# A change to a kernel

A Trainium2 kernel in raw Bass. Each change is traced through the code before it is run; then its result is given, and at the end why.

## The inputs

From the reference program:

~~~python
kernel_name = 'mk_lm_tower_d2_tok_ids1024_r4_b1ab86'
~~~

The reference program's inputs, by name, type and shape:

~~~text
x: int32 [2, 1024]
L0_tok_emb_weight: float32 [50257, 256]
L0_tok_lora_A: float32 [16, 50257]
L0_tok_lora_B: float32 [256, 16]
L0_attn_wq: float32 [256, 256]
L0_attn_bq: float32 [256]
L0_attn_wk: float32 [256, 256]
L0_attn_bk: float32 [256]
L0_attn_wv: float32 [256, 256]
L0_attn_bv: float32 [256]
L0_attn_wo: float32 [256, 256]
L0_attn_bo: float32 [256]
L0_attn_wi1: float32 [128, 256]
L0_attn_bi1: float32 [128]
L0_attn_wi2: float32 [1, 128]
L0_attn_bi2: float32 [1]
L0_ffn_gate_w: float32 [8, 256]
L0_ffn_expert_bias: float32 [8]
L0_ffn_w_up: float32 [8, 352, 256]
L0_ffn_w_down: float32 [8, 256, 352]
L0_ffn_shared_w_up: float32 [352, 256]
L0_ffn_shared_w_down: float32 [256, 352]
L1_attn_wq_lat: float32 [256, 64]
L1_attn_wk_lat: float32 [256, 64]
L1_attn_wv_lat: float32 [256, 64]
L1_attn_wq_heads: float32 [64, 256]
L1_attn_wk_heads: float32 [64, 256]
L1_attn_wv_heads: float32 [64, 256]
L1_attn_w_proj: float32 [256, 256]
L1_attn_b_proj: float32 [256]
L1_ffn_expert_sel: float32 [32, 256]
L1_ffn_keys: float32 [32, 256, 128]
L1_ffn_values: float32 [32, 128, 256]
~~~

## The kernel

This version passes the check below. Parts that the changes do not touch are left out, as marked.

~~~python
from contextlib import ExitStack
import concourse.bass as bass
from concourse import mybir
from concourse.bass import ds
F32 = mybir.dt.float32
F32R = mybir.dt.float32r
BF16 = mybir.dt.bfloat16
I32 = mybir.dt.int32
U32 = mybir.dt.uint32
ALU = mybir.AluOpType
ACT = mybir.ActivationFunctionType
AX = mybir.AxisListType
P = 128
B, S, D = 2, 1024, 256
N = B * S
NT = N // P
KD = D // P
QW = 512
NQ = N // QW
TQ = QW // P
R = 16
H, HD = 16, 16
G4 = 4
NU = B * H // G4
# ... lines 25 to 27 left out
QROWS = 96
E0, HID = 8, 352
HCH = [(c, min(P, HID - c)) for c in range(0, HID, P)]
# ... lines 31 to 36 left out
NXG, NY, NW, NYG = 4, 3, 3, 3
TOP0 = 2
SLOTS0 = (S * TOP0 // P + E0) * P
NQ0 = SLOTS0 // (2 * P)
# ... lines 41 to 43 left out
NPS = 4
# ... lines 45 to 48 left out
class Plan:
    def __init__(self, layer):
        self.layer = layer
        self.chunk = CK if layer == 0 else P
        self.nch = len(KCH) if layer == 0 else S // P
        if layer == 0:
            self.exps = [(qh, c, n, 0, QW) for qh in range(2) for c, (_, n) in enumerate(KCH)]
            self.maxes = [(qt, 0, TOPK, h, 1) for qt in range(S // P) for h in range(G4)]
            self.ahead = 7
        else:
            self.exps = []
            for qh, order in enumerate(((0, 3, 2, 1), (0, 7, 6, 5, 4, 3, 2, 1))):
                for c in order:
                    first = max(0, c * P - qh * QW)
                    self.exps.append((qh, c, P, first, QW - first))
            self.maxes = []
            for qt in range(S // P):
                for k0 in range(0, (qt + 1) * P, QW):
                    w = min(QW, (qt + 1) * P - k0)
                    per = min(G4, QW // w)
                    self.maxes += [(qt, k0, w, h, per) for h in range(0, G4, per)]
            self.ahead = 8
        self.ne, self.nm = len(self.exps), len(self.maxes)
        self.first = [min(g for g, e in enumerate(self.exps) if e[0] == qh) for qh in range(2)]
        self.last = [max(g for g, e in enumerate(self.exps) if e[0] == qh) for qh in range(2)]
        self.cuts = [g for g, e in enumerate(self.exps) if layer == 1 and e[1] * P >= e[0] * QW]
    def sequence(self):
        span = 3 * self.ne
        maxima = sorted([((v - 1) * span - self.ahead + i * span / self.nm, ("max", v, i))
                         for v in range(1, NU) for i in range(self.nm)] +
                        [(v * span - self.ahead + 1.5, ("maxrow", v)) for v in range(1, NU)])
        seq = [("max", 0, i) for i in range(self.nm)]
        early = [m for at, m in maxima if at < 0]
        seq += early[:2] + [("maxrow", 0)] + early[2:]
        for u in range(NU):
            for g in range(self.ne):
                rest = [("values", u, g - 1)] if g else [("values", u - 1, self.ne - 1)] if u else []
                if g == 1 and u:
                    rest.append(("turn", u - 1, 1))
                if g == self.last[0] + 2:
                    rest.append(("turn", u, 0))
                for k, part in enumerate(([("scores", u, g, 0)], [("scores", u, g, 1)], rest)):
                    slot = span * u + 3 * g + k
                    seq += part + [m for at, m in maxima if slot <= at < slot + 1]
        return seq + [("values", NU - 1, self.ne - 1), ("turn", NU - 1, 1)]
RINGED = ("max", "maxrow", "turn", "xot", "xpr", "xtr", "xgate", "xrank", "xeid",
          "sup", "sdn", "pt", "pu", "pd", "ytr", "lat", "pc", "vv", "fmax")
RING, WIDE = (4, 5, 7), (4, 5, 7, 0, 1, 2, 3, 6)
# ... lines 97 to 105 left out
def shared_steps(c):
    return [("sup", c, m) for m in range(len(HCH))] + [("sdn", c, half) for half in range(2)]
def pair_steps(qq):
    out = [("pt", *divmod(qq + 2, NQ0))] if qq + 2 < B * NQ0 else []
    if 0 <= qq + 1 < B * NQ0:
        out += [("pu", *divmod(qq + 1, NQ0), part) for part in range(2)]
    return out + ([("pd", *divmod(qq, NQ0))] if qq >= 0 else [])
def latent_steps(c):
    return [("ytr", c, k) for k in range(KD)] + [("lat", c, 0), ("lat", c, 1)] + \
        [("pc", 4 * c + i) for i in range(4)] + [("vv", c, 0), ("vv", c, 1)]
def norm_steps(b):
    return [("ystat", b, c, half) for c in range(2) for half in range(2)] + [("ysd", b)] + \
        [("ynorm", b, c, half) for c in range(2) for half in range(2)]
def middle():
    p1 = project_steps(1)
    at = [p1.index(x) for x in (("xpr", 1, 0, 0), ("xstat", 1, 0, 0), ("xstat", 1, 1, 0), ("xnorm", 1, 0, 0))]
    norms, columns = [x for x in p1[at[3]:] if x[0] == "xnorm"], [x for x in p1[at[3]:] if x[0] != "xnorm"]
    r0, r1 = route_steps(0), route_steps(1)
    shared, lat = [shared_steps(c) for c in range(NQ)], [latent_steps(c) for c in range(NQ)]
    up = len(HCH)
    out = [("left",)] + p1[:at[0]] + r0[:4] + p1[at[0]:at[0] + 1] + r0[4:6] + [("xrow", 0)] + p1[at[0] + 1:at[2]] + r0[6:]
    out += p1[at[2]:at[3]] + norms + shared[0][:up] + [("pw", q) for q in range(2)] + shared[1][:up] + shared[0][up:]
    out += columns + r1[:4] + shared[1][up:]
    for qq in range(-2, B * NQ0):
        out += pair_steps(qq)
        if qq == -2:
            out += r1[4:5]
        elif qq == -1:
# ... lines 134 to 152 stand in the diff
        out.append(s)
        out += seq[at + i * gap:at + (i + 1) * gap]
    return out + seq[at + len(steps) * gap:]
class Steps:
    def __init__(self, plan, parts):
        self.plan, self.all, self.where, self.count = plan, [], {}, {}
        k = 0
        for ring, seq in parts:
            cursor = 0
            for s in seq:
                at = None
                if s[0] in RINGED:
                    bank = ring[cursor % len(ring)]
                    cursor += 1
                    at = (k, bank, self.count.get(bank, 0))
                    self.count[bank] = at[2] + 1
                    k += 1
                self.all.append((*s, at))
                self.where[s] = at
    def bank_uses(self, step):
        _, bank, use = self.where[step]
        return bank, use + 1
    def last_maxes(self, v, kind, nm):
        last = {}
        for i in range(nm):
            bank, n = self.bank_uses(("max", v, i) if kind == "max" else (kind, i))
            last[bank] = n
        return last.items()
def lm_tower(nc, ids, table, loraB, wq, wk, wv, wo, wi1, wi2, bq, bk, bv, bo, bi1, bi2,
# ... lines 182 to 184 left out
    with ExitStack() as ctx:
        def sb(name, shape, dt=F32):
            return ctx.enter_context(nc.sbuf_tensor(name, shape, dt))
        def sem(name):
            return ctx.enter_context(nc.semaphore(name))
# ... lines 190 to 193 left out
        oN = sb("oN", [P, 8, NU, G4, HD])
        with ExitStack() as early:
            vaug = early.enter_context(nc.sbuf_tensor("vaug", [P, NU, 8, G4, 32], F32))
            arena = early.enter_context(nc.sbuf_tensor("arena", [P, 16384], F32))
        wbig = sb("wbig", [P, E1, 2 * D])
        tail = sb("tail", [P, 8192])
        ks = sb("ks", [P, 3, G4, S], BF16)
        qs = arena[:, 0:6144].bitcast(BF16).rearrange("p (a h t) -> p a h t", a=3, h=G4)
        pT = arena[:, 6144:10240].rearrange("p (a h t) -> p a h t", a=2, h=G4)
        oc = arena[:, 10240:11264].rearrange("p (a t) -> p a t", a=2)
        vst = arena[:, 11264:14336].rearrange("p (a c j r) -> p a c j r", a=3, c=8, j=G4)
        rows = arena[:, 0:NT * (D + R)].rearrange("p (t d) -> p t d", t=NT)
        aT = arena[0:R, 8192:8192 + N]
        oN_flat = oN[:].rearrange("p t u j r -> p (t u j r)")
        hi = oN_flat[:, 0:1024].rearrange("p (a t) -> p a t", a=2)
        sel = oN_flat[:, 1024:1024 + 8 * TOPK].rearrange("p (t k) -> p t k", t=8)
        xcT = oN_flat[:, 3480:3480 + KD * TOPK].rearrange("p (k n) -> p k n", k=KD)
        junk = qs[:, 2, :, :]
        junk_eq = arena[:, 13312:13824].bitcast(BF16).rearrange("p (b n) -> p b n", n=P)
        qf = arena[:, 6144:8192].rearrange("p (a t) -> p a t", a=NPS)
        rem = arena[:, 8192:10240].rearrange("p (a t) -> p a t", a=NPS)
        parts = arena[:, 10240:13312].bitcast(BF16).rearrange("p (a s t) -> p a s t", a=NPS, s=3)
        row = arena[:, 13824:15872].rearrange("p (b n) -> p b n", b=B)
# ... lines 217 to 225 stand in the diff
        hr0 = arena[:, 11456:12224].bitcast(BF16).rearrange("p (a m t) -> p a m t", a=2, m=3)
        hq0 = arena[:, 12224:12992].bitcast(BF16).rearrange("p (a m t) -> p a m t", a=2, m=3)
        xn_flat = xn[:].rearrange("p t d -> p (t d)")
        wpair = [w.bitcast(BF16).rearrange("p (i n) -> p i n", i=2) for w in
                 (arena[:, 13312:13312 + WCAT], arena[:, 13312 + WCAT:13312 + 2 * WCAT], xn_flat[:, 0:WCAT])]
        xg0 = oN_flat[:, 0:1024].bitcast(BF16).rearrange("p (a i d) -> p a i d", a=NXG, i=2)
        yg0 = oN_flat[:, 1792:3840].bitcast(BF16).rearrange("p (a k d) -> p a k d", a=8, k=TOP0)
        y0 = oN_flat[:, 1024:1792].bitcast(BF16).rearrange("p (a i d) -> p a i d", a=NY, i=2)
        xgT = tail[:, 0:1024].rearrange("p (a i k t) -> p a i k t", a=2, i=2, k=KD)
        hT = tail[:, 1024:1536].rearrange("p (a i t) -> p a i t", a=2, i=2)
        yb = tail[:, 1536:1536 + NY * 512].rearrange("p (a i d) -> p a i d", a=NY, i=2)
        wbuf = tail[:, 3072:3072 + NW * 1024].rearrange("p (a i n) -> p a i n", a=NW, i=2)
        ksf = ks[:].rearrange("p a h t -> p (a h t)").bitcast(F32)
        xg = ksf[:, 0:512 * NXG].rearrange("p (a i d) -> p a i d", a=NXG, i=2)
        xT_flat = xT[:].rearrange("p k n -> p (k n)")
        xTr = xT_flat[:, 0:2048].rearrange("p (k n) -> p k n", k=KD)
        slotted = xT_flat[:, 2048:3072].rearrange("p (t k e) -> p t k e", k=TOP1, e=E1)
        ger = xT_flat[:, 2048:2304].rearrange("p (t e) -> p t e", e=E1)
# ... lines 244 to 248 left out
        oTb = arena[:, 14336:16384].rearrange("p (a k t) -> p a k t", a=2, k=KD)
# ... lines 250 to 274 left out
        before = sb("before", [P, P])
# ... lines 276 to 282 left out
        impc = sb("impc", [P, B, 8])
# ... lines 284 to 326 left out
        qd = nc.dram_tensor("q_parts", [3, B, D, S], BF16, kind="Internal").ap()
        kd = nc.dram_tensor("k_parts", [3, B, D, S], BF16, kind="Internal").ap()
        xs_d = [nc.dram_tensor(f"sorted_x{g}", [n, D], F32, kind="Internal").ap() for g, n in enumerate(SLOTS)]
        w0_d = nc.dram_tensor("expert0_weights", [P, E0 * WCAT], BF16, kind="Internal").ap()
        xs0_d = [nc.dram_tensor(f"sorted0_x{b}", [SLOTS0, D], BF16, kind="Internal").ap() for b in range(B)]
        ys0_d = [nc.dram_tensor(f"sorted0_y{b}", [SLOTS0, D], BF16, kind="Internal").ap() for b in range(B)]
        ys_d = [nc.dram_tensor(f"sorted_y{g}", [n, D], F32, kind="Internal").ap() for g, n in enumerate(SLOTS)]
        ids_in, table_in = sem("ids_in"), [sem(f"rows_in{c}") for c in range(NQ)]
        w_emb, w_l0, w_l0b, w_proj_in, w_l1 = sem("w_emb"), sem("w_l0"), sem("w_l0b"), sem("w_proj_in"), sem("w_l1")
        w_moe, w_moeb, w0_cast = sem("w_moe"), sem("w_moeb"), sem("expert0_weights_cast")
        consts, ones_in = sem("consts"), sem("ones_ready")
# ... lines 338 to 347 left out
        pc_mm, pc_f, pc_12, pc_3 = sem("piece_mm"), sem("piece_f"), sem("piece_12"), sem("piece_3")
        pc_r = sem("piece_rest")
        pc_out = [sem(f"piece_out{a}") for a in range(NPS)]
# ... lines 351 to 359 left out
        mx_mm = [sem(f"ring_step{l}") for l in range(2)]
# ... lines 361 to 368 left out
        clear0, xrow_in, sc0_out = sem("sorted0_rows_cleared"), [sem(f"scaled_rows{k}") for k in range(TOP0)], [sem(f"rows0_scattered{b}") for b in range(B)]
        xg0_in = [sem(f"pair0_rows_in{a}") for a in range(NXG)]
        hs_f, hs_in, hr_in, hq_in = sem("shared_relu"), sem("shared_square"), sem("pair0_relu"), sem("pair0_square")
        y0_in, w0_in, y0_out = sem("pair0_result"), sem("pair0_weights"), [sem(f"pair0_stored{a}") for a in range(NY)]
# ... lines 373 to 381 left out
        PLANS = [Plan(0), Plan(1)]
        seq1 = PLANS[1].sequence()
        seq1 = [s for s in seq1 if s[:2] != ("max", 0)]
        seq1 = weave(seq1, seq1.index(("scores", NU - 1, 0, 0)), 1, project_steps(0) + route_steps(0))
        seq0 = PLANS[0].sequence()
        seq0 = weave(seq0, seq0.index(("scores", NU - 1, 0, 0)), 1, project_steps(0))
        STEPS = [Steps(PLANS[0], [(RING, seq0), (WIDE, middle())]),
                 Steps(PLANS[1], [(RING, seq1), (WIDE, [("left",)] + project_steps(1)), ((0, 1), route_steps(1))])]
        NPC0 = 12
# ... lines 391 to 399 left out
        def _(sp):
# ... lines 401 to 412 left out
            for i, w in enumerate((wq_lat, wk_lat, wv_lat, wv_lat)):
                sp.dma_start(wl_sb[:, :, i, :], kparts(w)).then_inc(w_l1, 16)
            for i, (w, r) in enumerate(((wq_heads, 0), (wk_heads, LAT), (wv_heads, 0))):
# ... lines 416 to 419 left out
            def store_pieces(first, n, where, base):
                for s in range(first, first + n):
                    sp.wait_ge(pc_3, s + 1)
                    sp.wait_ge(pc_12, s + 1)
                    dst, b, cg, c0, w = where(s - base)
                    sp.dma_start(dst[:, b, cg * P:(cg + 1) * P, c0:c0 + w].rearrange("s p t -> p s t"),
                                 parts[:, s % NPS, :, 0:w]).then_inc(pc_out[s % NPS], 16)
            def load(layer, u, a):
                nk = TOPK if layer == 0 else S
                for src, dst, sel_, w in ((qd, qs, QPART, S), (kd, ks, KPART, nk)):
                    for r, part in enumerate(sel_):
# ... lines 431 to 434 left out
            def load_group(u, r):
                for src, dst, sel_ in ((qd, qs, QPART), (kd, ks, KPART)):
                    rows_ = src[sel_[r]].rearrange("b (g j r) t -> (b g) r j t", g=G4, j=G4)
                    sp.dma_start(dst[16 * r:16 * r + 16, u, :, :], rows_[u]).then_inc(qk_in[1][u], 16)
            def pieces_stored(n):
                for a in range(NPS):
                    sp.wait_ge(pc_out[a], 16 * ((n - a + NPS - 1) // NPS))
# ... lines 442 to 452 left out
            def attention_dma(layer):
                steps = STEPS[layer]
                def mrow(u):
                    bank, n = steps.bank_uses(("maxrow", u))
                    sp.wait_ge(mx_free[layer][bank], n)
                    sp.dma_start(qs[QROWS:QROWS + 1, u % 3, :, :].rearrange("o h (q j) -> o (h q) j", j=P),
# ... lines 459 to 461 left out
                for v in range(2, NU):
# ... lines 463 to 467 left out
                mrow(NU - 1)
            def q0(i):
                b, i = divmod(i, 6)
                return (qd, b, i // 2, (i % 2) * QW, QW) if i < 4 else (kd, b, i - 4, 0, TOPK)
            store_pieces(0, NPC0 // B, q0, 0)
            first_loads(NPC0 // B)
            store_pieces(NPC0 // B, NPC0 // B, q0, 0)
            pieces_stored(NPC0)
# ... lines 476 to 478 left out
            for b in range(B):
# ... lines 480 to 483 left out
            sp.dma_start(shu_sb[:, :, :], kparts(sh_up)).then_inc(w_moe, 16)
            for m, (c, n) in enumerate(HCH):
                sp.dma_start(shd_sb[0:n, m, :], sh_down[c:c + n, :]).then_inc(w_moe, 16)
# ... lines 487 to 491 left out
            def load_pair0(b, q):
                qq = NQ0 * b + q
                if q == 0:
                    sp.wait_ge(sc0_out[b], 16 * NROW)
                if qq >= NXG:
                    b_, q_ = divmod(qq - NXG, NQ0)
                    sp.wait_ge(mx_mm[0], STEPS[0].where[("pt", b_, q_)][0] + 1)
                sp.dma_start(xg0[:, qq % NXG, :, :],
                             xs0_d[b][2 * P * q:2 * P * (q + 1), :].rearrange("(i p) d -> p i d", p=P))\
                  .then_inc(xg0_in[qq % NXG], 16)
            def store_pair0(b, q):
                qq = NQ0 * b + q
                sp.wait_ge(y0_in, qq + 1)
                sp.dma_start(ys0_d[b][2 * P * q:2 * P * (q + 1), :].rearrange("(i p) d -> p i d", p=P),
                             y0[:, qq % NY, :, :]).then_inc(y0_out[qq % NY], 16)
            bank, n = STEPS[0].bank_uses(("xot", 1, 1, KD - 1))
            sp.wait_ge(mx_free[0][bank], n)
            for qq in range(NXG):
                load_pair0(0, qq)
            for qq in range(B * NQ0):
                if qq + NXG < B * NQ0:
                    load_pair0(*divmod(qq + NXG, NQ0))
                store_pair0(*divmod(qq, NQ0))
            def q1(i):
# ... lines 516 to 529 stand in the diff
            sp.wait_ge(act_left, 5)
            for i in range(8):
                e = slice(i * E1 // 8, (i + 1) * E1 // 8)
                sp.dma_start(wbig[:, e, :], e_w[:, e, :]).then_inc(wbig_in, 16)
            def load_pair(q):
                g, j = PAIRS[q]
                if j == 0:
                    sp.wait_ge(sc_out[g], 16 * TOP1 * GROUPS[g][1])
                if q >= NXG:
                    sp.wait_ge(x_turned, q - NXG + 1)
                sp.dma_start(xg[:, q % NXG, :, :],
                             xs_d[g][2 * P * j:2 * P * (j + 1), :].rearrange("(i p) d -> p i d", p=P))\
                  .then_inc(xg_in[q % NXG], 16)
            def store_pair(q):
                g, j = PAIRS[q]
                sp.wait_ge(y_in, q + 1)
                sp.dma_start(ys_d[g][2 * P * j:2 * P * (j + 1), :].rearrange("(i p) d -> p i d", p=P),
                             yb[:, q % NY, :, :]).then_inc(y_out[q % NY], 16)
            for q in range(NXG):
# ... lines 549 to 564 left out
        def _(pool):
# ... lines 566 to 591 left out
            def add_bias(first, bias):
                for c in range(NQ):
# ... lines 594 to 597 left out
            def third_part(s, w):
                a = s % NPS
                pool.wait_ge(pc_12, s + 1)
                if s >= NPS:
                    pool.wait_ge(pc_out[a], 16 * (s // NPS))
                nc.gpsimd.tensor_tensor(parts[:, a, 2, 0:w], rem[:, a, 0:w], parts[:, a, 1, 0:w],
                                        ALU.subtract).then_inc(pc_3, 1)
            def second_part(s, w):
                a = s % NPS
                pool.wait_ge(pc_f, s + 1)
                if s >= NPS:
                    pool.wait_ge(pc_out[a], 16 * (s // NPS))
                link(nc.gpsimd.tensor_tensor(rem[:, a, 0:w], qf[:, a, 0:w], parts[:, a, 0, 0:w], ALU.subtract))
                nc.gpsimd.tensor_copy(parts[:, a, 1, 0:w], rem[:, a, 0:w]).then_inc(pc_12, 1)
            def attention_pool(layer):
                plan = PLANS[layer]
                ne, nch, keys, cuts = plan.ne, plan.nch, plan.chunk, plan.cuts
                def stage_values(u):
                    if u >= 2:
                        pool.wait_ge(p_free[layer], ne * (u - 2) + 2)
                    nc.gpsimd.tensor_copy(vst[0:keys, u % 3, 0:nch, :, :], vaug[0:keys, u, 0:nch, :, :])\
# ... lines 619 to 642 left out
                for what, *i, _ in STEPS[layer].all:
                    if what == "values":
# ... lines 645 to 647 left out
                        if g == 0 and u < NU - 1:
# ... lines 649 to 658 left out
            nc.gpsimd.memset(vaug[:], 1.0).then_inc(ones_in, 1)
            pool.wait_ge(ones_in, 1)
            nc.gpsimd.memset(ks[QROWS:QROWS + 1, :, :, :], -1.0).then_inc(ones_in, 1)
            pool.wait_ge(ones_in, 2)
            for s in range(NPC0):
                w = QW if s % 6 < 4 else TOPK
                second_part(s, w)
                third_part(s, w)
            nc.gpsimd.dma_start(w0_d, w_cat).then_inc(w0_cast, 16)
            for a in range(NPS):
                pool.wait_ge(pc_out[a], 16 * NPC0 // NPS)
# ... lines 670 to 678 left out
            def gather0(t):
                b = t // 8
                if t % 8 == 0:
                    for a in range(NY):
                        pool.wait_ge(y0_out[a], 16 * len(range(a, NQ0 * (b + 1), NY)))
                if t >= 8:
                    pool.wait_ge(comb0, t - 7)
                for k in range(TOP0):
                    nc.gpsimd.indirect_dma_start(
                        yg0[:, t % 8, k, :], None, ys0_d[b],
                        bass.IndirectOffsetOnAxis(posu[:, t, k:k + 1].bitcast(U32), 0))\
                      .then_inc(yg_in[t % 8], 16)
            def batch_bias(b):
                pool.wait_ge(x_norm[1], 4 * b + 4)
                for c in (2 * b, 2 * b + 1):
                    hc = h[:, c * TQ:(c + 1) * TQ, :]
                    nc.gpsimd.tensor_tensor(hc, hc, bp_sb[:].unsqueeze(1).broadcast_to([P, TQ, D]), ALU.add)\
                      .then_inc(biased, 1)
            pool.wait_ge(clear0, 16 * B)
            scatter0(0)
            scatter0(1)
            bank, n = STEPS[0].bank_uses(("xot", 1, 1, KD - 1))
            pool.wait_ge(mx_free[0][bank], n)
# ... lines 702 to 718 stand in the diff
            def gather(g):
                t0, n = GROUPS[g]
                for a in range(NY):
                    pool.wait_ge(y_out[a], 16 * len(range(a, GFIRST[g + 1], NY)))
                for t in range(t0, t0 + n):
                    if t >= NYG:
                        pool.wait_ge(combined, t - NYG + 1)
                    for k in range(TOP1):
                        nc.gpsimd.indirect_dma_start(
                            yg[:, t % NYG, k, :], None, ys_d[g],
                            bass.IndirectOffsetOnAxis(posu[:, t, k:k + 1].bitcast(U32), 0))\
                          .then_inc(yg_in[t % NYG], 16)
            for b in range(B):
                for t in range(8):
                    for k in range(TOP1):
                        scatter(b, t, k)
            bank, n = STEPS[1].bank_uses(("xot", 1, 1, KD - 1))
            pool.wait_ge(mx_free[1][bank], n)
# ... lines 737 to 739 left out
        def _(dve):
# ... lines 741 to 755 left out
            def normalize(i, c):
                dve.wait_ge(sd_in, 4 * i + c + 1)
                link(nc.vector.reciprocal(rstd[:], sd[:]))
                for t in range(TQ):
                    ins = nc.vector.tensor_scalar(xn[:, c * TQ + t, :], h[:, c * TQ + t, :], mv[:, t, 0:1],
                                                  rstd[:, t:t + 1], ALU.subtract, ALU.mult)
# ... lines 762 to 764 left out
            def attention_dve(layer):
                steps = STEPS[layer]
                free = mx_free[layer]
                def max_step(v, i, k, bank, of=layer):
                    nm = PLANS[of].nm
# ... lines 770 to 777 left out
                    if i < nm - 1:
                        return
                    for b, n in steps.last_maxes(v, "max" if of == layer else "fmax", nm):
# ... lines 781 to 800 left out
                def add_product(b, c, half, k, bank):
                    t0 = 8 * b + 4 * c + 2 * half
# ... lines 803 to 807 left out
                def statistics_of(i, b, c, half):
                    t0 = 4 * c + 2 * half
                    if i == 1:
                        dve.wait_ge(comb0, 8 * b + t0 + 2)
                    else:
                        bank, n = steps.bank_uses(("xpr", b, c, half))
# ... lines 814 to 818 left out
                def normalize_of(i, b, c, half):
                    if c == 0 and half == 0:
                        if i == 1:
                            dve.wait_ge(mx_mm[0], steps.where[("pd", B - 1, NQ0 - 1)][0] + 1)
                        dve.wait_ge(x_sd[i], b + 1)
                        link(nc.vector.reciprocal(rstd8, sd8))
                    for t in range(4 * c + 2 * half, 4 * c + 2 * half + 2):
                        ins = nc.vector.tensor_scalar(xn[:, 8 * b + t, :], h[:, 8 * b + t, :], mv8[:, t, 0:1],
                                                      rstd8[:, t:t + 1], ALU.subtract, ALU.mult)
# ... lines 828 to 866 left out
                def scan_ranks(b, k, bank):
                    hops = (1, 2, 4) if layer == 0 else (1, 2, 4, 8, 16)
                    last = r_scan[:, 1, :]
# ... lines 870 to 875 left out
                    for i, s in enumerate(hops):
                        x, y = r_scan[:, i % 2, :], r_scan[:, (i + 1) % 2, :]
                        link(nc.vector.tensor_tensor(y[:, 16:done], x[:, 16:done], x[:, 16 - s:done - s], ALU.add))
                    nc.vector.tensor_scalar(r_over[:, :, 0], last[:, 16:done], pidx, None, ALU.is_le, ALU.add,
                                            accum_out=eidc[:, b:b + 1]).then_inc(eidc_in[layer], 1)
                    nc.vector.scalar_tensor_tensor(r_base, last[:, 15:done - 1].unsqueeze(1).broadcast_to([P, 8, E]),
# ... lines 882 to 894 left out
                def shared_square(c, m, k, bank):
                    n = HCH[m][1]
                    dve.wait_ge(hs_f, 3 * c + m + 1)
                    x = hs[c % 2][0:n, m, :]
                    nc.vector.tensor_tensor(x, x, x, ALU.mult).then_inc(hs_in, 1)
                def shared_add(c, half, k, bank):
                    hc = h[:, 4 * c + 2 * half:4 * c + 2 * half + 2, :]
# ... lines 902 to 904 left out
                def pair_square(b, q, part):
                    qq = NQ0 * b + q
# ... lines 907 to 913 left out
                def pair_weights0(b, q):
                    qq = NQ0 * b + q
# ... lines 916 to 922 left out
                    if qq >= NW0:
                        b_, q_ = divmod(qq - NW0, NQ0)
                        dve.wait_ge(mx_mm[0], steps.where[("pd", b_, q_)][0] + 1)
                    for i in range(2):
                        e = dve.value_load(eidi[0:1, b, 2 * q + i:2 * q + i + 1], min_val=0, max_val=E0 - 1)
                        ins = nc.vector.tensor_copy(wpair[qq % NW0][:, i:i + 1, :], wcat[:, ds(e, 1), :])
                    ins.then_inc(w0_in, 1)
                def rows_by_gate(b):
                    if b:
                        dve.wait_ge(sc0_out[b - 1], 16 * NROW)
                    for t in range(8):
                        nc.vector.tensor_scalar(xrow[:, TOP0 * t, :], xn[:, 8 * b + t, :], gk0[:, 8 * b + t, 0:1], None,
                                                ALU.mult).then_inc(xrow_in[0], 1)
                def combine0(b, i):
                    t = 8 * b + i
                    bank, n = steps.bank_uses(("sdn", t // 4, (t // 2) % 2))
                    dve.wait_ge(free[bank], n)
                    dve.wait_ge(yg_in[t % 8], 16 * TOP0 * (t // 8 + 1))
                    link(nc.vector.tensor_tensor(h[:, t, :], yg0[:, t % 8, 0, :], h[:, t, :], ALU.add))
                    nc.vector.tensor_tensor(h[:, t, :], yg0[:, t % 8, 1, :], h[:, t, :], ALU.add).then_inc(comb0, 1)
# ... lines 943 to 952 stand in the diff
                    for t in range(2):
                        ins = nc.vector.tensor_copy(
                            vaug[:, 4 * (n // 8):4 * (n // 8) + 4, n % 8 + t, :, 0:HD],
                            ps[:, bank, t * D:(t + 1) * D].rearrange("p (g j r) -> p g j r", g=G4, j=G4))
                    ins.then_inc(v_in, 1)
                    dve.wait_ge(v_in, 6 + 2 * c + half + 1)
                    dve.sem_inc(free[bank], 1)
                nc.vector.memset(r_scan[:, :, 0:16], 0.0)
                for what, *i, at in steps.all:
                    if what == "max":
                        max_step(*i, *at[:2])
                    elif what == "fmax":
                        max_step(0, *i, *at[:2], 1)
                    elif what == "maxrow":
                        max_row(*i, *at[:2])
                    elif what == "turn":
                        norm(*i, *at[:2])
                    elif what == "left":
                        bank, n = steps.bank_uses(("turn", NU - 1, 1))
                        dve.wait_ge(free[bank], n)
                        dve.sem_inc(dve_left, 1)
# ... lines 974 to 981 left out
                    elif what == "sdn":
# ... lines 983 to 987 left out
                    elif what == "pt" and i[0] * NQ0 + i[1] >= 2:
# ... lines 989 to 991 left out
                    elif what == "comb":
# ... lines 993 to 1009 left out
            for c in range(NQ):
                dve.wait_ge(table_in[c], 16 * TQ)
                dve.wait_ge(prod, c + 1)
                for half in range(2):
                    t0 = c * TQ + 2 * half
                    ins = nc.vector.scalar_tensor_tensor(
                        h[:, t0:t0 + 2, :], quad_banks(c)[:, 2 * half:2 * half + 2, :], 2.0,
# ... lines 1017 to 1026 left out
            for b in range(B):
# ... lines 1028 to 1059 left out
            dve.wait_ge(ones_in, 1)
            for b in range(B):
                for c, (_, n) in enumerate(KCH):
                    dve.wait_ge(v_mm, 3 * b + c + 1)
                    nc.vector.tensor_tensor(
                        vaug[0:n, 4 * b:4 * b + 4, c, :, 0:HD],
# ... lines 1066 to 1071 left out
            def pair_weights(q):
                g, j = PAIRS[q]
                if j == 0:
                    bank, n = STEPS[1].bank_uses(("xeid", g))
# ... lines 1076 to 1084 left out
            def combine(t):
                dve.wait_ge(yg_in[t % NYG], 16 * TOP0 * B + 16 * TOP1 * (t // NYG + 1))
# ... lines 1087 to 1103 left out
        def _(act):
# ... lines 1105 to 1107 left out
            def ln_columns(i, c):
                act.wait_ge(tr_mm, 4 * i + c + 1)
                nc.scalar.activation(xT[:, :, c * QW:(c + 1) * QW], ps[:, 4 + 2 * (c % 2):6 + 2 * (c % 2), :],
# ... lines 1111 to 1114 left out
            def piece(s, w, scale, bias):
                a = s % NPS
                act.wait_ge(pc_mm, s + 1)
                if s >= NPS:
                    act.wait_ge(pc_12, s - NPS + 1)
                    act.wait_ge(pc_out[a], 16 * (s // NPS))
                nc.scalar.activation(qf[:, a, 0:w], ps[:, s % 2, 0:w], ACT.Identity, bias=bias, scale=scale)
                nc.scalar.activation(parts[:, a, 0, 0:w], ps[:, s % 2, 0:w], ACT.Identity, bias=bias, scale=scale)\
                  .then_inc(pc_f, 1)
            def attention_act(layer):
                steps = STEPS[layer]
                plan, free = steps.plan, mx_free[layer]
                ne = plan.ne
                def evacuate(u, qh):
                    act.wait_ge(p_free[layer], ne * u + plan.last[qh] + 3)
                    nc.scalar.activation(oc[:, qh, :], ps[:, 6, :], ACT.Copy).then_inc(o_free[layer], 1)
                def probs(u, g, pair):
# ... lines 1132 to 1138 left out
                    if pair == 1:
                        if g == 0 and u > 0:
                            evacuate(u - 1, 1)
                        if g == plan.last[0] + 1:
# ... lines 1143 to 1149 left out
                def columns_half(b, c, kd, k, bank):
                    act.wait_ge(mx_mm[layer], k + 1)
                    if layer == 0:
                        dst = xT[:, kd, (2 * b + c) * QW:(2 * b + c + 1) * QW]
                    else:
                        dst = xTr[:, kd, c * QW:(c + 1) * QW]
# ... lines 1156 to 1172 left out
                def shared_relu(c, m, k, bank):
                    n = HCH[m][1]
                    act.wait_ge(mx_mm[0], k + 1)
                    nc.scalar.activation(hs[c % 2][0:n, m, :], ps[0:n, bank, :], ACT.Relu).then_inc(free[bank], 1)
                    act.wait_ge(free[bank], steps.where[("sup", c, m)][2] + 1)
# ... lines 1178 to 1182 left out
                def pair_relu(b, q, part, k, bank):
                    qq = NQ0 * b + q
# ... lines 1185 to 1192 left out
                def pair_result0(b, q, k, bank):
                    qq = NQ0 * b + q
# ... lines 1195 to 1201 left out
                def norm_columns(c, kd, k, bank):
                    act.wait_ge(mx_mm[0], k + 1)
                    nc.scalar.activation(xT[:, kd, c * QW:(c + 1) * QW], ps[:, bank, :], ACT.Copy)\
# ... lines 1205 to 1208 left out
                def piece_parts(q, k, bank):
                    s, a, scale = NPC0 + q, (NPC0 + q) % NPS, 0.25 if q % 4 < 2 else 1.0
                    act.wait_ge(mx_mm[0], k + 1)
                    act.wait_ge(pc_r, q - NPS + 1) if q >= NPS else act.wait_ge(pc_12, NPC0)
                    act.wait_ge(pc_out[a], 16 * (s // NPS))
                    nc.scalar.activation(qf[:, a, :], ps[:, bank, :], ACT.Copy, scale=scale)
                    nc.scalar.activation(parts[:, a, 0, :], ps[:, bank, :], ACT.Copy, scale=scale).then_inc(pc_f, 1)
                    act.wait_ge(pc_f, s + 1)
                    act.sem_inc(free[bank], 1)
                for what, *i, at in steps.all:
                    if what == "scores":
                        probs(*i)
                    elif what == "turn" and i == [NU - 1, 1]:
                        evacuate(NU - 1, 1)
                    elif what == "left":
                        act.wait_ge(o_free[layer], 1 + 2 * NU)
# ... lines 1225 to 1243 left out
                    elif what == "lat":
# ... lines 1245 to 1252 left out
            for c in range(NQ):
                act.wait_ge(aT_mm, c + 1)
                nc.scalar.activation(aT[:, c * QW:(c + 1) * QW], ps[0:R, 2 * (c % 2), :], ACT.Copy).then_inc(aT_sb, 1)
                if c:
                    ln_scalar(0, c - 1)
            ln_scalar(0, NQ - 1)
# ... lines 1259 to 1268 left out
            for c in range(NQ):
                if c + 1 < NQ:
                    hidden_importance(c + 1)
                act.wait_ge(imp_mm, c + 1)
                nc.scalar.activation(row[:, c // 2, (c % 2) * QW:(c % 2 + 1) * QW], ps[:, 4 + c, :],
                                     ACT.Identity, bias=bi2_sb[:]).then_inc(imp_in, 1)
            for b in range(B):
                for i in range(4):
                    piece(6 * b + i, QW, 0.25, bq4[:, i // 2:i // 2 + 1])
# ... lines 1278 to 1281 left out
            act.wait_ge(pc_f, NPC0)
            act.sem_inc(act_left, 1)
            attention_act(0)
            act.wait_ge(pc_12, NPC0 + 16)
# ... lines 1286 to 1314 left out
        def _(pe):
# ... lines 1316 to 1327 left out
            def pair_turn(q):
                pe.wait_ge(xg_in[q % NXG], 16 * (q // NXG + 1))
                if q < 2:
                    pe.wait_ge(mx_free[1][6 + q], STEPS[1].count[6 + q])
# ... lines 1332 to 1338 left out
            def pair_up(q):
                pe.wait_ge(x_cols, q + 1)
                pe.wait_ge(w_in, q + 1)
                if q < 2:
                    pe.wait_ge(mx_free[1][2 + q], STEPS[1].count[2 + q])
# ... lines 1344 to 1350 left out
            def pair_down(q):
                pe.wait_ge(h_in, q + 1)
                if q < 2:
                    pe.wait_ge(mx_free[1][4 + q], STEPS[1].count[4 + q])
# ... lines 1355 to 1360 left out
            def pairs(first, last):
                for q in range(first, last):
# ... lines 1363 to 1368 left out
            def attention_pe(layer):
                steps = STEPS[layer]
# ... lines 1371 to 1377 left out
                def scores(u, g, pair):
# ... lines 1379 to 1384 left out
                    for j in range(2):
                        hd = 2 * pair + j
                        mm = pe.matmul(ps[0:n, 2 * pair + j, 0:w], ks[0:QROWS + 1, a, hd, c * chunk:c * chunk + n],
                                       qs[0:QROWS + 1, a, hd, qh * QW + q0:qh * QW + q0 + w],
                                       start=True, stop=True)
                    mm.then_inc(st_mm[layer], 1)
                def values(u, g):
# ... lines 1392 to 1400 left out
                    for j in range(G4):
                        mm = pe.matmul(ps[32 * j:32 * j + 32, 6, q0:q0 + w], vst[0:n, a, c, j, :],
                                       pT[0:n, g % 2, j, 0:w], start=(g in plan.first), stop=(g in plan.last),
# ... lines 1404 to 1411 left out
                def max_scores(v, i, at, of=layer):
# ... lines 1413 to 1418 left out
                    for j in range(per):
                        mm = pe.matmul(ps[:, bank, j * w:(j + 1) * w], qs[0:QROWS, a, hd + j, qt * P:(qt + 1) * P],
                                       ks[0:QROWS, a, hd + j, k0:k0 + w], start=(j == 0),
# ... lines 1422 to 1442 left out
                def product(b, c, half, at):
                    if half == 0:
# ... lines 1445 to 1448 left out
                    for t in range(2):
                        for k in range(KD):
                            mm = pe.matmul(ps[:, bank, t * D:(t + 1) * D],
                                           oTb[:, c, k, (2 * half + t) * P:(2 * half + t + 1) * P],
# ... lines 1453 to 1493 left out
                def shared_up(c, m, at):
# ... lines 1495 to 1501 left out
                    for k in range(KD):
                        mm = pe.matmul(ps[0:n, bank, :], shu_sb[:, k, c0:c0 + n], xT[:, k, c * QW:(c + 1) * QW],
                                       start=(k == 0), stop=(k == KD - 1))
                    mm.then_inc(mx_mm[0], 1)
                def shared_down(c, half, at):
                    pe.wait_ge(hs_in, 3 * c + 3)
                    bank = ring_bank(at)
                    for t in range(2):
                        for m, (_, n) in enumerate(HCH):
                            tt = 2 * half + t
                            mm = pe.matmul(ps[:, bank, t * D:(t + 1) * D], hs[c % 2][0:n, m, tt * P:(tt + 1) * P],
                                           shd_sb[0:n, m, :], start=(m == 0), stop=(m == 2))
                    mm.then_inc(mx_mm[0], 1)
                def pair_turn0(b, q, at):
                    qq = NQ0 * b + q
# ... lines 1517 to 1523 left out
                def pair_up0(b, q, part, at):
                    qq = NQ0 * b + q
                    if part == 0:
                        pe.wait_ge(w0_in, qq + 1)
# ... lines 1528 to 1538 left out
                def pair_down0(b, q, at):
                    qq = NQ0 * b + q
                    pe.wait_ge(hq_in, 2 * qq + 2)
                    bank = ring_bank(at)
                    for i in range(2):
                        for m, (_, n) in enumerate(HCH):
# ... lines 1545 to 1554 left out
                def latent(c, i, at):
# ... lines 1556 to 1559 left out
                    for k in range(KD):
                        mm = pe.matmul(ps[:, bank, :], wl_sb[:, k, 2 * i:2 * i + 2, :].rearrange("p a l -> p (a l)"),
                                       xT[:, k, c * QW:(c + 1) * QW], start=(k == 0), stop=(k == KD - 1))
                    mm.then_inc(mx_mm[0], 1)
                def piece(q, at):
                    c, i = divmod(q, 4)
                    done, n = steps.bank_uses(("lat", c, 0))
                    pe.wait_ge(free[done], n)
                    bank = ring_bank(at)
                    pe.matmul(ps[:, bank, :], wh_sb[:, i // 2, (i % 2) * P:(i % 2 + 1) * P], latqk[:, c % 2, :],
                              start=True, stop=True).then_inc(mx_mm[0], 1)
                def value_rows(c, half, at):
                    done, n = steps.bank_uses(("lat", c, 1))
                    pe.wait_ge(free[done], n)
                    bank = ring_bank(at)
                    for t in range(2):
                        tt = 2 * half + t
                        mm = pe.matmul(ps[:, bank, t * D:(t + 1) * D], latv[:, c % 2, tt * P:(tt + 1) * P],
                                       wh_sb[:, 2, :], start=True, stop=True)
                    mm.then_inc(mx_mm[0], 1)
                pe.sem_inc(p_free[layer], 2)
                pe.sem_inc(o_free[layer], 1)
                pe.wait_ge(ones_in, 2 + layer)
                pe.wait_ge(w_l1, 16 * 11)
                pe.wait_ge(w_proj_in, 16 * (1 + layer))
                for what, *i, at in steps.all:
                    if what == "scores":
                        scores(*i)
                    elif what == "values":
                        values(*i)
                    elif what == "max":
                        max_scores(*i, at)
                    elif what == "fmax":
                        max_scores(0, *i, at, 1)
                    elif what == "maxrow":
                        max_row(*i, at)
                    elif what == "turn":
                        turn(*i, at)
                    elif what == "left":
                        pe.wait_ge(p_in[layer], 2 * ne * NU)
                        pe.wait_ge(o_free[layer], 1 + 2 * NU)
                    elif what == "xot":
                        out_half(*i, at)
                    elif what == "xpr":
# ... lines 1604 to 1614 left out
                    elif what == "sdn":
# ... lines 1616 to 1624 left out
                    elif what == "lat":
# ... lines 1626 to 1632 left out
            for c in range(NQ):
# ... lines 1634 to 1647 left out
            transposes(0, NQ - 1)
# ... lines 1649 to 1651 left out
            for c in range(NQ + 1):
                if c < NQ:
# ... lines 1654 to 1656 left out
                    for k in range(KD):
                        mm = pe.matmul(ps[:, 2 + c % 2, :], wi1_sb[:, k, :], xT[:, k, c * QW:(c + 1) * QW],
# ... lines 1659 to 1665 left out
            for b in range(B):
                for i in range(4):
# ... lines 1668 to 1670 left out
                    for k in range(KD):
                        mm = pe.matmul(ps[:, s % 2, :], wq_sb[:, k, (i // 2) * P:(i // 2 + 1) * P],
                                       xT[:, k, b * S + (i % 2) * QW:b * S + (i % 2 + 1) * QW],
# ... lines 1674 to 1676 left out
                pe.wait_ge(imp_in, NQ)
# ... lines 1678 to 1690 left out
                for c, (c0, n) in enumerate(KCH):
# ... lines 1692 to 1702 left out
def kernel(x, L0_tok_emb_weight, L0_tok_lora_A, L0_tok_lora_B, L0_attn_wq, L0_attn_bq, L0_attn_wk, L0_attn_bk,
# ... lines 1704 to 1743 left out
    return r.results[0]["out"].reshape(B, S, D)
~~~

## The check

Each version is built for the chip and then run in the instruction-level simulator with its race detector on. The run must end, and the outputs must be finite and agree with the reference within bounds. A version can fail by a data race, a semaphore race, a deadlock, NaN or inf, wrong values, a read of memory that it has not written, or a refusal by the build. The simulator fills memory that was never written with NaN and refuses most reads of bytes that still belong to an earlier tile. The race detector takes semaphore waits and drains, with what follows from them, as order. Queue order serves between TensorE's matmuls and transposes, except in the row-tile case below; on another engine it does not order a compute instruction's write after an earlier compute instruction's read, whatever the distance. It also counts as data races, when nothing orders them, two engines on one PSUM bank and 32-partition quadrant, reads included; two matmuls from different row tiles of one tiling mode into one bank and quadrant; and two Pool instructions in which different Q7 cores both read or both write the same 16 partitions, the cores being counted from each operand's start partition. A wait on an engine's compute instruction covers its earlier compute instructions. Most reads of SBUF or PSUM bytes last written under another tensor's name are refused, padding included.

## Change 1, to the kernel above

~~~diff
--- before.py
+++ after.py
@@ -134,19 +134,19 @@
             out += r1[5:] + [("xrow", 1)]
         elif 0 <= qq - NQ0 - 3 < 8:
             out.append(("comb", 0, qq - NQ0 - 3))
-    out += norm_steps(0) + shared[2][:up] + shared[3][:up] + lat[0][:2] + shared[2][up:]
-    stats, last = [norm_steps(1)[2 * c:2 * c + 2] for c in range(2)], norm_steps(1)[4:]
+    firsts = [("fmax", i) for i in range(Plan(1).nm)]
+    out += norm_steps(0) + shared[2][:up] + lat[0][:2] + shared[3][:1] + lat[0][2:4] + shared[3][1:up]
+    out += lat[0][4:] + lat[1]
+    stats, last = norm_steps(1)[:4], norm_steps(1)[4:]
     for c in range(2):
+        out += shared[2 + c][up:]
         for half in range(2):
-            out += [("comb", 1, 4 * c + 2 * half + i) for i in range(2)] + stats[c][half:half + 1]
-        if c == 0:
-            out += lat[0][2:4] + shared[3][up:]
-    out += lat[0][4:] + last + lat[1] + lat[2]
-    firsts = [("fmax", i) for i in range(Plan(1).nm)]
-    out += lat[3][:4]
-    for n, s in enumerate(lat[3][4:]):
-        out += [s] + firsts[4 * n:4 * n + 4]
-    return out + firsts[4 * len(lat[3][4:]):]
+            out += [("comb", 1, 4 * c + 2 * half + i) for i in range(2)] + stats[2 * c + half:2 * c + half + 1]
+    out += last + lat[2][:4]
+    for s in lat[2][4:] + lat[3]:
+        out += [s] + firsts[:2]
+        firsts = firsts[2:]
+    return out + firsts
 def weave(seq, at, gap, steps):
     out = seq[:at]
     for i, s in enumerate(steps):
@@ -217,9 +217,9 @@
         latqk = arena[:, 13312:14336].rearrange("p (a t) -> p a t", a=2)
         latv = arena[:, 14336:15360].rearrange("p (a t) -> p a t", a=2)
         wcat = arena[:, 0:E0 * WCAT // 2].bitcast(BF16).rearrange("p (e n) -> p e n", e=E0)
-        shu_sb = arena[:, 5888:6592].rearrange("p (k f) -> p k f", k=KD)
-        shd_sb = arena[:, 6592:7360].rearrange("p (m d) -> p m d", m=3)
-        hs = [arena[:, 7360:8896].rearrange("p (m t) -> p m t", m=3),
+        shu_sb = tail[:, 4096:4800].rearrange("p (k f) -> p k f", k=KD)
+        shd_sb = tail[:, 4800:5568].rearrange("p (m d) -> p m d", m=3)
+        hs = [tail[:, 5568:7104].rearrange("p (m t) -> p m t", m=3),
               ks[:, 2, :, :].rearrange("p h t -> p (h t)").bitcast(F32)[:, 0:1536].rearrange("p (m t) -> p m t", m=3)]
         xrow = arena[:, 8896:10944].bitcast(BF16).rearrange("p (j d) -> p j d", j=NROW)
         xgT0 = arena[:, 10944:11456].bitcast(BF16).rearrange("p (a i k t) -> p a i k t", a=2, i=2, k=KD)
@@ -516,14 +516,12 @@
                 c, i = divmod(i, 4)
                 return (qd if i < 2 else kd, c // 2, i % 2, (c % 2) * QW, QW)
             store_pieces(NPC0, 8, q1, NPC0)
-            store_pieces(NPC0 + 8, 1, q1, NPC0)
             pieces_stored(NPC0 + 8)
-            sp.wait_ge(mx_mm[0], STEPS[0].where[("sdn", NQ - 1, 1)][0] + 1)
-            for r in range(6):
-                load_group(0, r)
-            store_pieces(NPC0 + 9, 7, q1, NPC0)
-            for r in range(6):
-                load_group(1, r)
+            sp.wait_ge(w0_in, B * NQ0)
+            for u in range(2):
+                for r in range(6):
+                    load_group(u, r)
+            store_pieces(NPC0 + 8, 8, q1, NPC0)
             pieces_stored(NPC0 + 16)
             attention_dma(1)
             sp.wait_ge(dve_left, 5)
@@ -702,17 +700,12 @@
             for t in range(NT):
                 gather0(t)
             pool.wait_ge(w_l1, 16 * 11)
-            for q in range(16):
-                third_part(NPC0 + q, QW)
-                if q == 3:
-                    pool.wait_ge(mx_mm[0], STEPS[0].where[("sdn", NQ - 1, 1)][0] + 1)
-                    pool.wait_ge(pc_3, NPC0 + 4)
-                    nc.gpsimd.memset(ks[QROWS:QROWS + 1, 2, :, :], -1.0).then_inc(ones_in, 1)
-                    pool.wait_ge(ones_in, 3)
-                elif q == 7:
-                    batch_bias(0)
-                elif q == 11:
-                    batch_bias(1)
+            batch_bias(0)
+            pool.wait_ge(mx_mm[0], STEPS[0].where[("sdn", NQ - 1, 1)][0] + 1)
+            nc.gpsimd.memset(ks[QROWS:QROWS + 1, 2, :, :], -1.0).then_inc(ones_in, 1)
+            pool.wait_ge(ones_in, 3)
+            batch_bias(1)
+            pool.wait_ge(pc_3, NPC0 + 16)
             for a in range(NPS):
                 pool.wait_ge(pc_out[a], 16 * (NPC0 + 16) // NPS)
             attention_pool(1)
@@ -943,10 +936,12 @@
                 def rest_of_piece(q):
                     a = (NPC0 + q) % NPS
                     dve.wait_ge(pc_f, NPC0 + q + 1)
-                    dve.wait_ge(pc_3, NPC0 + q - NPS + 1)
                     nc.vector.tensor_tensor(rem[:, a, :], qf[:, a, :], parts[:, a, 0, :], ALU.subtract).then_inc(pc_r, 1)
                     dve.wait_ge(pc_r, q + 1)
                     nc.vector.tensor_copy(parts[:, a, 1, :], rem[:, a, :]).then_inc(pc_12, 1)
+                    dve.wait_ge(pc_12, NPC0 + q + 1)
+                    nc.vector.tensor_tensor(parts[:, a, 2, :], rem[:, a, :], parts[:, a, 1, :], ALU.subtract)\
+                      .then_inc(pc_3, 1)
                 def keep_values(c, half, k, bank):
                     n = 4 * c + 2 * half
                     dve.wait_ge(mx_mm[0], k + 1)
~~~

### Trace

**Step 1. Hunks in order.**
- `middle()`: reorders `sup`/`sdn` of chunks 2 and 3, the `lat` steps and the `comb` steps. `fmax` now starts after `lat[2][:4]`, two per step.
- Views: `shu_sb`, `shd_sb` and `hs[0]` move from `arena[:, 5888:8896]` to `tail[:, 4096:7104]`.
- SP: one wait on the last `sdn` becomes `w0_in >= B * NQ0`. Both groups load before the last eight piece stores.
- Pool: the `third_part` loop goes. Bias, the `ks` row memset and a wait on `pc_3` remain.
- DVE: `rest_of_piece` gains the third subtract, which increments `pc_3`.

**Step 2. The third part on DVE.**
New write: `parts[:, a, 2, :]`. Could the store of piece s-4 still be reading it? `act.wait_ge(pc_out[a], 16 * (s // NPS))` precedes the activation that raises `pc_f` to s+1, and DVE waits on that. For q=0, s=12 the count is 48, three stores of slot 0. For q=7, s=19, slot 3, it is 64. For q=15, s=27 it is 96.
Is the rewrite of `rem[:, a]` at q+4 ordered after the new read at q? That read raises `pc_3`, the SP store waits on `pc_3`, its completion raises `pc_out`, ACT waits on that, and `pc_f` follows. The chain closes.
The read of `parts[:, a, 1]` follows `dve.wait_ge(pc_12, NPC0 + q + 1)`. All operands are in SBUF and start at partition 0, so they are legal.

**Step 3. Who increments `pc_3`?**
Pool does so twelve times at the start, and DVE sixteen times afterwards. `pieces_stored(NPC0)` on SP separates the two phases. The Pool loop that used to increment for q is gone, so the total is 28, which matches `pool.wait_ge(pc_3, NPC0 + 16)`.

**Step 4. Can the new SP order deadlock?**
NQ0 = (16+8)*128/256 = 12, so `w0_in` must reach 24, one per pair. PE meets `fmax` 0 after `pc` 8, and it needs group 0, hence pieces q=0..7. These lie in `lat[0]` and `lat[1]`, earlier in every queue. ACT at q=12 needs piece q=8 stored, and SP stores it after issuing the group loads, whose inputs are already stored. No cycle appears.
The loads write `qs` slots 0 and 1, `arena` 0:4096. The `wcat` reads there are finished once `w0_in` is 24.
The maxima count is 1+2+4+4+5+6+8+8 = 38. The loop places 32 and returns 6, so none is lost.

**Step 5. The step order.**
`comb` 1, 0..3 waits on `sdn` of chunk 2, which now precedes it, and `comb` 1, 4..7 follows `sdn` of chunk 3. The slices `stats[2 * c + half]` cover the four statistics. `ytr` 0 writes `xT` chunk 0, whose `sup` readers came earlier on PE. `batch_bias(0)` waits on `x_norm[1] >= 4`. The memset of `ks` slot 2 still waits for the last `sdn`. These hold.

**Step 6. What are the bytes of `tail`?**
`vaug` and `arena` are entered into `early`, and that stack closes before `wbig = sb(...)` and `tail = sb(...)`. Their space is therefore free for reuse.
Sizes in floats per partition: `vaug` 8*8*4*32 = 8192 and `arena` 16384, together 24576. For `wbig`, layer 1 scans with hops 1..16, and `ger` has 256 = 8*32 elements, so E1 reads as 32 and `wbig` is 16384. `tail` is 8192. The sum is again 24576.
Could they be disjoint instead? Two such blocks are 192 KiB, `oN` is 16 KiB and `ks` is 24 KiB, already 232 KiB. The Trainium skill's SBUF page leaves about 208 KiB usable. They must overlap.
In allocation order `wbig` covers `vaug` and `arena[0:8192]`, and `tail` covers `arena[8192:16384]`. The code agrees: `wbig` is loaded only after `sp.wait_ge(act_left, 5)`, once attention has left the arena.

**Step 7. The new views in arena columns.**
- `shu_sb`: tail 4096:4800, arena 12288:12992.
- `shd_sb`: tail 4800:5568, arena 12992:13760.
- `hs[0]`: tail 5568:7104, arena 13760:15296.

Arena users in the same phase are `hq0` 12224:12992 and `wpair[0]`/`wpair[1]`. WCAT reads as 5888*2/8 = 1472, so these are 13312:14784 and 14784:16256. The old range 5888:8896 lay between `wcat` and `xrow` and met none of them. The new range meets all three.

**Step 8. First trips.**
The sequence in `middle()` is `shared[0][:up]`, `("pw", 0)`, `("pw", 1)`, `shared[1][:up]`, `shared[0][up:]`.
DVE squares `hs[0]` for m=0..2, taking `hs_in` to 3. At `pw` it then runs `pair_weights0`: `nc.vector.tensor_copy(wpair[qq % NW0][:, i:i + 1, :], wcat[:, ds(e, 1), :])`. For qq=0 this writes 13312:14784, and for qq=1 14784:16256.
PE in `shared_down(0, half)` waits `pe.wait_ge(hs_in, 3 * c + 3)`, that is 3, takes its bank with `ring_bank(at)`, then reads `hs[0]` (13760:15296) and `shd_sb` (12992:13760).
Does anything order the DVE copies against those reads? `hs_in` 3 comes before the copies. The printed `pw` wait, on `pd`, applies only for `qq >= NW0`. `w0_in` is waited for by `pair_up0`, later on PE. Lines 916 to 922 are left out and cannot be judged. No printed wait puts the copies after `sdn` 0, and none puts `sdn` 0 after the copies. This is an unordered write and read of the same bytes.

**Step 9. Later damage.**
`pair_square` writes `hq0` over `shu_sb` under the name `arena`. `sup` of chunks 2 and 3 then reads `shu_sb` as `tail`, without a reload. That read would be refused even with good order. At `sdn` 0 the same refusal is possible if the DVE copy has already landed.

**Step 10. Weighing.**
The piece chain, the counts and the SP order hold. The move into `tail` does not: the space is the upper half of the live arena. The fault met first is at `pw` 0 and 1 beside `sdn` 0, where DVE writes and PE reads are unordered on any schedule. The refused read under another tensor's name is the close rival, certain by `sup` 2 but possibly hidden behind the race. The forecast is a data race.

Verdict before the run: it fails with a data race (chance of passing: 5 in 100).

### Result

The version read memory that it had not written, or went out of bounds.

~~~text
RuntimeError: Attempt to read data for sbuf tensor tail (id: 13) accessed memory that's potentially conflicting with
  - arena (line 197, 
~~~

## Trying a fix

Steps 6 and 9 found this: the refused read is of `tail`, conflicting with `arena`; the message is cut there, so neither instruction nor range is shown. This repair looks for `arena` or `ks` space that survives the `qf` and `rem` writes until `sdn` 3, with chunk 2's `hs` kept separate.

~~~diff
--- before.py
+++ after.py
@@ -218,8 +218,9 @@
         latv = arena[:, 14336:15360].rearrange("p (a t) -> p a t", a=2)
         wcat = arena[:, 0:E0 * WCAT // 2].bitcast(BF16).rearrange("p (e n) -> p e n", e=E0)
-        shu_sb = tail[:, 4096:4800].rearrange("p (k f) -> p k f", k=KD)
-        shd_sb = tail[:, 4800:5568].rearrange("p (m d) -> p m d", m=3)
-        hs = [tail[:, 5568:7104].rearrange("p (m t) -> p m t", m=3),
-              ks[:, 2, :, :].rearrange("p h t -> p (h t)").bitcast(F32)[:, 0:1536].rearrange("p (m t) -> p m t", m=3)]
+        shu_sb = arena[:, 6144:6848].rearrange("p (k f) -> p k f", k=KD)
+        ks2 = ks[:, 2, :, :].rearrange("p h t -> p (h t)").bitcast(F32)
+        shd_sb = [ks2[:, 1536:1792], ks2[:, 1792:2048], arena[:, 5888:6144]]
+        hs = [x.rearrange("p (m t) -> p m t", m=3) for x in
+              (arena[:, 7360:8896], ks2[:, 0:1536], arena[:, 4096:5632], ks2[:, 0:1536])]
         xrow = arena[:, 8896:10944].bitcast(BF16).rearrange("p (j d) -> p j d", j=NROW)
         xgT0 = arena[:, 10944:11456].bitcast(BF16).rearrange("p (a i k t) -> p a i k t", a=2, i=2, k=KD)
@@ -484,5 +485,5 @@
             sp.dma_start(shu_sb[:, :, :], kparts(sh_up)).then_inc(w_moe, 16)
             for m, (c, n) in enumerate(HCH):
-                sp.dma_start(shd_sb[0:n, m, :], sh_down[c:c + n, :]).then_inc(w_moe, 16)
+                sp.dma_start(shd_sb[m][0:n, :], sh_down[c:c + n, :]).then_inc(w_moe, 16)
             for i in range(4):
                 if i == 0:
@@ -889,5 +890,5 @@
                     n = HCH[m][1]
                     dve.wait_ge(hs_f, 3 * c + m + 1)
-                    x = hs[c % 2][0:n, m, :]
+                    x = hs[c][0:n, m, :]
                     nc.vector.tensor_tensor(x, x, x, ALU.mult).then_inc(hs_in, 1)
                 def shared_add(c, half, k, bank):
@@ -1169,5 +1170,5 @@
                     n = HCH[m][1]
                     act.wait_ge(mx_mm[0], k + 1)
-                    nc.scalar.activation(hs[c % 2][0:n, m, :], ps[0:n, bank, :], ACT.Relu).then_inc(free[bank], 1)
+                    nc.scalar.activation(hs[c][0:n, m, :], ps[0:n, bank, :], ACT.Relu).then_inc(free[bank], 1)
                     act.wait_ge(free[bank], steps.where[("sup", c, m)][2] + 1)
                     act.sem_inc(hs_f, 1)
@@ -1505,6 +1506,6 @@
                         for m, (_, n) in enumerate(HCH):
                             tt = 2 * half + t
-                            mm = pe.matmul(ps[:, bank, t * D:(t + 1) * D], hs[c % 2][0:n, m, tt * P:(tt + 1) * P],
-                                           shd_sb[0:n, m, :], start=(m == 0), stop=(m == 2))
+                            mm = pe.matmul(ps[:, bank, t * D:(t + 1) * D], hs[c][0:n, m, tt * P:(tt + 1) * P],
+                                           shd_sb[m][0:n, :], start=(m == 0), stop=(m == 2))
                     mm.then_inc(mx_mm[0], 1)
                 def pair_turn0(b, q, at):
~~~

No `tail` view remains in this phase. `shu_sb` dies at `sup` 3, before `qf` is written; the down weights avoid both phases' buffers; chunk 2's `hs` reuses `wcat` bytes after PE has passed `w0_in` 24. The later `qs` slot 2 load follows `sdn` 3 through the stored pieces. The risks are a left-out view in `ks` slot 2 above column 1536, and a left-out wait before the weight load. The unchanged reordering may hide another fault. Chance of passing: 73 in 100.

The patched version failed with a data race.

~~~text
RaceCondition: Serialization hazard (Pool instruction with Q7 core 6 writing SBUF partitions 96-111 then Pool instruction with Q7 core 0 writing SBUF partitions 96-111): the earlier instruction is Pool instruction #155 and engine Pool is only synchronized with Pool instructions through #89 when the current instruction issues; two Q7 cores both reading, or both writing, the same 16 SBUF partitions at the same time can corrupt data and hang the Pool engine (seen on trn2 hardware). Make the Pool engine wait for the earlier instruction's completion before it issues the current one.
Earlier instruction:
I-1275 :  PL TensorTensor out=[dt.float32@h_set+1024:[[4096, 128], [1, 1024]]] in=[dt.float32@h_set+1024:[[4096, 128], [1, 1024]], dt.float32@bp_sb_set:[[256, 128], [0, 4], [1, 256]]] op=AluOpType.add  update:S[bias_in_residual]++1
Current instruction:
[cut]
~~~

### A second try, on top of the first

The refused `tail` read is gone, and a fault that it hid now shows. Instruction #155 is a `batch_bias(0)` add on `h` with 128 partitions, so core 6 writes 96-111. The current instruction is cut, but core 0 on 96-111 fits the `ks[QROWS:QROWS + 1, 2, :, :]` memset, which starts at partition 96. Change 1 moved that memset behind `batch_bias(0)`, and waiting for the last `sdn` does not cover the bias adds. Before the change, the memset at `q == 3` preceded the bias at `q == 7`. The repair must order both pairs. Placing `batch_bias(0)` after `pool.wait_ge(ones_in, 3)` restores that order; waiting on the bias semaphore would need a count resting on left-out lines. `batch_bias(1)` then starts at partition 0 like its predecessor, with matching cores.

~~~diff
--- before.py
+++ after.py
@@ -702,8 +702,8 @@
                 gather0(t)
             pool.wait_ge(w_l1, 16 * 11)
-            batch_bias(0)
             pool.wait_ge(mx_mm[0], STEPS[0].where[("sdn", NQ - 1, 1)][0] + 1)
             nc.gpsimd.memset(ks[QROWS:QROWS + 1, 2, :, :], -1.0).then_inc(ones_in, 1)
             pool.wait_ge(ones_in, 3)
+            batch_bias(0)
             batch_bias(1)
             pool.wait_ge(pc_3, NPC0 + 16)
~~~

The detector already held Pool synchronized through #89. The instructions between #89 and the two bias adds are likely the scatters and gathers, so the earlier memset should meet no unfinished compute instruction. `ones_in` 3 then covers core 0 before any bias add. Delaying `batch_bias(0)` behind the last `sdn` adds no visible cycle, since the kernel before the change had that order too. Remaining risk lies in layer 1, which the run may not have reached. Chance of passing: 80 in 100.

The patched version passed the check.

The run confirms the buffer placement together with the Pool order, though not on a chip. The Pool hunk is the only difference between the last two runs, while the hunks of the first try were not tested one by one. This is a cure: chunk 2's `hs` takes bytes of `wcat` whose last read is over, and the memset precedes both bias calls. It gives up running `batch_bias(0)` before the last `sdn`, as the kernel before the change did too. That columns from 1536 of `ks` slot 2 were free, and what lies between #89 and #155, were guesses at left-out lines.

## Why change 1 failed

The check refuses most reads of bytes last written under another tensor's name. Before the change these views lay under `arena`, in columns 5888:8896, clear of `wcat` and `xrow`. On a chip the weights moved into `tail` would be overwritten too, by the code's own layout (not run).

The second fault falls under the check's Pool rule: two Pool instructions in which different Q7 cores both read or both write the same 16 partitions need a wait or an explicit drain between them, with the cores counted from each operand's start partition. The message cuts off the later instruction. That it is the memset is inferred from its start at partition 96 and from the run that passed once `batch_bias(0)` followed it. The Trainium skill's GPSIMD page says that consecutive Pool instructions are no barrier between the cores. Before the change, `pool.wait_ge(ones_in, 3)` stood between the memset and both bias calls.

The trace in hindsight. Steps 6 and 7 found the first cause, but the list in step 7 is incomplete. `latqk` (13312:14336), `latv` (14336:15360) and the `parts` slots (10240:13312) also meet the new views. Step 10 went wrong by ranking "a data race" above the refused read.

Step 9 already held the stronger evidence. `hq0` covers all of `shu_sb`, the pair steps write it before `sup` of chunks 2 and 3, and nothing printed reloads `shu_sb` after its one `sp.dma_start(shu_sb[:, :, :], kparts(sh_up))`. That read is wrong even with perfect order. Step 8 noted that part of `pair_weights0` could not be judged, so on the printed lines its race was only possible. A certain fault should have ranked above it.

Step 5 looked at the bias and the `ks` memset separately and passed both. It checked their waits on other engines and not the order between the two Pool instructions, and the second fault was there. Step 1 had already missed it: it lists the bias and the memset as what remains and does not note that the memset now follows `batch_bias(0)`.

The counts in steps 3 and 4 hold on a recount: 28 for `pc_3`, 24 for `w0_in`, 38 maxima. The race of step 8 has no place in the patched version, where `shd_sb` and `hs[0]` share no bytes with `wpair`.

To carry over. When views are moved onto a tensor allocated after an `ExitStack` has closed, map them to the columns of the closed tensors and list every write to those columns during the views' life. If a write falls between a load and a later read with no reload, rank that refused read above a race that rests on left-out lines. When Pool instructions are reordered, count the cores of each operand from its start partition, and compare each instruction with every earlier one that Pool has not yet waited for. Where different cores both read or both write the same 16 partitions, look for a wait or an explicit drain between the two.
